# A change to a kernel

A Trainium2 kernel in raw Bass. Each change is traced through the code before it is run; then its result is given, and at the end why.

## The inputs

The reference program's inputs, by name, type and shape:

~~~text
L0_attn_x: float32 [2, 2048, 512]
L0_attn_Wq: float32 [512, 512]
L0_attn_Wk: float32 [128, 512]
L0_attn_Wv: float32 [128, 512]
L0_attn_Wo: float32 [512, 512]
L0_ffn_gate_w: float32 [8, 512]
L0_ffn_gate_b: float32 [8]
L0_ffn_bias: float32 [8]
L0_ffn_w1: float32 [8, 352, 512]
L0_ffn_b1: float32 [8, 352]
L0_ffn_w2: float32 [8, 512, 352]
L0_ffn_b2: float32 [8, 512]
L0_c: float32 [2, 512]
L0_wmod: float32 [512, 3072]
~~~

## The kernel

This version passes the check below. Parts that the changes do not touch are left out, as marked.

~~~python
from contextlib import ExitStack
import numpy as np
import concourse.bass as bass
from concourse import mybir
F32 = mybir.dt.float32
F32R = mybir.dt.float32r
I32 = mybir.dt.int32
U32 = mybir.dt.uint32
F16 = mybir.dt.float16
ALU = mybir.AluOpType
ACT = mybir.ActivationFunctionType
AX = mybir.AxisListType
P = 128
B, S, DM = 2, 2048, 512
H, G, D = 16, 4, 32
REP = H // G
C = DM // P
NB = S // P
NT = B * NB
SUP = 4
# ... lines 21 to 25 left out
E, HF = 8, 352
HC = [(0, 128), (128, 128), (256, 96)]
ROUTES = 2 * NT * P
ST = ROUTES // P + E
ROWS = ST * P
def apart(engine, sem):
    engine.sem_inc(sem, 1)
# ... lines 33 to 37 left out
    def sb(self, name, shape, dt=F32):
        return self.ctx.enter_context(self.nc.sbuf_tensor(name, shape, dt))
    def ps(self, name, shape):
        return self.ctx.enter_context(self.nc.psum_tensor(name, shape, F32))
    def sem(self, name):
        self.sems.append(self.nc.alloc_semaphore(name))
        return self.sems[-1]
# ... lines 45 to 47 left out
class LayerNorm:
# ... lines 49 to 65 left out
    def deviation(self, nc, dve, t):
# ... lines 67 to 72 left out
        nc.vector.tensor_scalar(self.var[:], self.mean[:, :, 1], EPS, None, ALU.add).then_inc(self.var_done, 1)
# ... lines 74 to 95 left out
def modulation(nc, c_t, wmod, mod_dram, rows_bc, fetch, rest_in):
    with ExitStack() as ctx:
# ... lines 98 to 115 left out
        with nc.Block() as block:
            @block.sync
            def _(sp):
# ... lines 119 to 122 left out
                def spread(rows, arrived):
                    sp.wait_ge(rows_done, rows[-1] + 1)
                    for v in rows:
                        q = 32 * (v % 4)
                        sp.dma_start(mod_dram[v], row[q:q + B, v, :]).then_inc(mod_out, 16)
# ... lines 128 to 133 left out
                sp.wait_ge(bc_in, 2 * B * 16)
# ... lines 135 to 139 left out
            def _(dve):
                dve.wait_ge(tanh_done, 1)
                nc.vector.scalar_tensor_tensor(out=act_c[:], in0=th[:], scalar=1.0, in1=ct[:],
                                               op0=ALU.add, op1=ALU.mult).then_inc(silu_step, 1)
                dve.wait_ge(silu_step, 1)
                nc.vector.tensor_scalar(act_c[:], act_c[:], 0.5, None, ALU.mult).then_inc(silu_step, 1)
                for v in range(6):
# ... lines 147 to 150 left out
                    elif v in (CA, CB):
                        nc.vector.tensor_scalar(row[q, v, :], pm[q, v, :], 1.0, None, ALU.add).then_inc(rows_done, 1)
                    else:
# ... lines 154 to 157 left out
                        nc.vector.scalar_tensor_tensor(out=mag[q, k, :], in0=sgn[q, k, :], scalar=-1.0,
                                                       in1=pm[q, v, :], op0=ALU.add, op1=ALU.mult).then_inc(row_step, 1)
# ... lines 160 to 162 left out
                        nc.vector.scalar_tensor_tensor(out=row[q, v, :], in0=sgn[q, k, :], scalar=-1.0,
                                                       in1=mag[q, k, :], op0=ALU.add, op1=ALU.mult).then_inc(rows_done, 1)
            @block.tensor
            def _(pe):
                pe.wait_ge(silu_step, 2)
                for k in range(C):
                    pe.wait_ge(w_in[k], 16)
                    for v in range(6):
                        q = 32 * (v % 4)
                        last = nc.tensor.matmul(pm[q:q + B, v, :], act_c[:, k, :], w[:, k, v * DM:(v + 1) * DM],
                                                start=(k == 0), stop=(k == C - 1), tile_position=(0, q))
                        if k == C - 1:
                            last.then_inc(mod_done, 1)
RX_P = 8
def projections(nc, x, xt, x_in, wq, wk, wv, idn, q_scale, weights_in, rest_in, rows_bc, v_all, q_dram, k_dram):
    RX, RH, RT, RO, RS = RX_P, 4, 2, 4, 2
    BODY = 2 * SUP
    ITEMS = G + 2
    PAIRS = G + 1
    with ExitStack() as ctx:
# ... lines 183 to 199 left out
        with nc.Block() as block:
            @block.sync
            def _(sp):
                sp.wait_ge(rest_in, 4 * B * 16)
                with sp.Fori(1, NT // BODY) as n:
                    for l in range(BODY):
                        sp.wait_ge(norm_done, n * BODY + l + 1)
                        sp.dma_start(xt[:, l % RX, :], x[bass.ds(n * (BODY * P) + l * P, P), :])\
                          .then_inc(x_in[l % RX], 16)
            @block.vector
            def _(dve):
                dve.sem_inc(norm_done, RX)
                dve.sem_inc(lo_done, PAIRS)
                def norm(n, l):
                    dve.wait_ge(tp_done, n * BODY + l + 1)
                    ln.centre(nc, hn[:, l % RH, :], xt[:, l % RX, :], l % SUP, row_of(rows_bc, n, CA)).then_inc(norm_done, 1)
                    dve.wait_ge(norm_done, RX + n * BODY + l + 1)
                    ln.shift(nc, hn[:, l % RH, :], l % SUP, row_of(rows_bc, n, SA)).then_inc(h_done, 1)
                def statistics(n, u):
                    for j in range(SUP):
                        l = u * SUP + j
                        dve.wait_ge(x_in[l % RX], (n + 1) * 16)
# ... lines 222 to 231 left out
                def body(n, more):
                    for u in range(2):
                        ahead = u == 0 or more
                        after = (n, 1) if u == 0 else (n + 1, 0)
                        if ahead:
                            statistics(*after)
                        for item in range(PAIRS):
                            if ahead and item < SUP:
                                norm(after[0], after[1] * SUP + item)
                            split(n, u, item)
# ... lines 242 to 248 left out
            def _(act):
                act.sem_inc(ht_done, RT)
                act.sem_inc(v_done, 1)
                for slot in range(RS):
                    act.sem_inc(stage_out[slot], 32)
# ... lines 254 to 280 left out
                def values(n, u):
                    bank = (u * ITEMS + G + 1) % RO
                    act.wait_ge(out_done, 2 * ITEMS + (n * 2 + u + 1) * ITEMS)
                    nc.scalar.activation(v_all[:, bass.ds(n * BODY + u * SUP, SUP), :],
                                         po[bank][:].rearrange("p (j c) -> p j c", c=P), ACT.Copy).then_inc(v_done, 1)
                def body(n, more):
                    for u in range(2):
                        ahead = u == 0 or more
                        after = (n, SUP) if u == 0 else (n + 1, 0)
                        if ahead:
                            ln.root(nc, act, n * 2 + u + 1)
                        for item in range(PAIRS):
                            high(n, u, item)
                            if ahead and item < SUP:
                                transposed(after[0], after[1] + item)
                        values(n, u)
# ... lines 297 to 299 left out
                with act.Fori(0, NT // BODY - 1) as n:
                    body(n, True)
                body(NT // BODY - 1, False)
# ... lines 303 to 305 left out
            def _(pe):
                pe.sem_inc(tp_done, RH)
                pe.sem_inc(out_done, 2 * ITEMS)
                pe.wait_ge(weights_in, 5 * 16)
                def transposes(n, l):
                    pe.wait_ge(h_done, n * BODY + l + 1)
                    pe.wait_ge(ht_done, n * BODY + l + 1)
                    for c in range(C):
                        last = nc.tensor.transpose(tp[l % RT][:, c, :], hn[:, l % RH, c * P:(c + 1) * P], idn[:])
                    last.then_inc(tp_done, 1)
                def project(n, u, item):
# ... lines 317 to 320 left out
                    elif item == RO - 1:
# ... lines 322 to 324 left out
                    if item <= G:
                        for c in range(C):
                            w = wq[:, c, item * P:(item + 1) * P] if item < G else wk[:, c, :]
                            last = nc.tensor.matmul(po[bank][:], w, ht[:, u, c, :], start=(c == 0), stop=(c == C - 1))
                    else:
                        for j in range(SUP):
                            for c in range(C):
                                last = nc.tensor.matmul(po[bank][:, j * P:(j + 1) * P],
                                                        ht[:, u, c, j * P:(j + 1) * P], wv[:, c, :],
                                                        start=(c == 0), stop=(c == C - 1))
                    last.then_inc(out_done, 1)
                def body(n, more):
                    for u in range(2):
                        ahead = u == 0 or more
                        after = (n, SUP) if u == 0 else (n + 1, 0)
                        pe.wait_ge(ht_done, RT + n * BODY + (u + 1) * SUP)
                        for item in range(ITEMS):
                            project(n, u, item)
                            if ahead and item < SUP:
                                transposes(after[0], after[1] + item)
                for l in range(SUP):
                    transposes(0, l)
                with pe.Fori(0, NT // BODY - 1) as n:
                    body(n, True)
                body(NT // BODY - 1, False)
# ... lines 350 to 375 left out
def attention(nc, q_dram, k_dram, o_dram, dist, ident, v_all):
# ... lines 377 to 391 left out
    with ExitStack() as ctx:
        m = Mem(nc, ctx)
        idn = m.sb("a_idn", [P, P])
# ... lines 395 to 425 left out
        with nc.Block() as block:
            @block.sync
            def _(sp):
                sp.dma_start(idn[:], ident).then_inc(const_in, 16)
# ... lines 430 to 437 left out
                def queries(load):
# ... lines 439 to 441 left out
                    for s in range(4):
                        for k, first in enumerate((NB - (l + 1) * 2, l * 2)):
                            sp.dma_start(qp[s * D:(s + 1) * D, load % 2, :, k, :].bitcast(F32),
                                         q_dram[u, s // 2, :, first * P:(first + 2) * P]
# ... lines 446 to 473 left out
            def _(dve):
                def minimum(hs):
# ... lines 476 to 488 left out
                    nc.vector.tensor_tensor_reduce(out=xs[:, n % XR, r, row:row + b - a], in0=sp_ps[hs % 2][:, 0:b - a],
                                                   in1=dst[:, off + a:off + b], scale=float(SLOPES[pair.group * REP + r]),
                                                   scalar=start, op0=ALU.add, op1=ALU.min,
# ... lines 492 to 525 left out
            def _(act):
# ... lines 527 to 535 left out
                def after(pieces):
                    for hs in pieces:
                        n, k = divmod(hs, HALVES)
                        r, h = half_of(k)
                        if h:
                            exponential(n, h - 1, r)
                def copy(n, b):
                    s = n * BLOCKS + b
                    act.wait_ge(tr_done, s + 1)
                    if s >= PR:
                        act.wait_ge(pv_done, s - PR + 1)
                    nc.scalar.activation(pt[:, s % PR, :], bank(n, b)[:], ACT.Copy).then_inc(copied["A"], 1)
                def reciprocals(n):
                    act.wait_ge(rtr_done, n + 1)
                    if n >= 2:
                        act.wait_ge(o_done, n - 1)
                    nc.scalar.activation(rt[:, n % 2, :], bank(n, "sums")[:, 0:2 * P], ACT.Copy).then_inc(rt_done, 1)
# ... lines 553 to 564 stand in the diff
                def scores(hs):
                    n, k = divmod(hs, HALVES)
                    r, h = half_of(k)
                    pair = pairs[n]
                    qb, a, b, _ = pair.part(h)
                    if k == 0:
                        if pair.pair == 0:
                            pe.wait_ge(k_in[pair.u % 2], (pair.u // 2 + 1) * 64)
                        if n % 2 == 0:
                            pe.wait_ge(q_in[pair.load % 2], (pair.load // 2 + 1) * 128)
                    if hs >= 2:
                        pe.wait_ge(min_done, hs - 1)
                    for c in range(a, b, WIDE):
                        e = min(b, c + WIDE)
                        last = nc.tensor.matmul(sp_ps[hs % 2][:, c - a:e - a],
                                                qp[:, pair.load % 2, r, h // 2, qb % 2 * P:(qb % 2 + 1) * P],
                                                kp[:, pair.u % 2, c:e], start=True, stop=True)
                    last.then_inc(qk_done, 1)
# ... lines 583 to 592 left out
                def transposes(n, b):
                    pair = pairs[n]
                    if b == 0:
                        pe.wait_ge(exp_done, n * 2 * REP + REP)
                    if b == pair.split:
                        pe.wait_ge(exp_done, (n + 1) * 2 * REP)
                    wait_bank(n, b)
                    for r in range(REP):
                        last = nc.tensor.transpose(bank(n, b)[:, r * P:(r + 1) * P],
                                                   xs[:, n % XR, r, b * P:(b + 1) * P], idn[:])
                    last.then_inc(tr_done, 1)
                def products(n, b):
# ... lines 605 to 610 left out
                    for r in range(REP):
                        last = nc.tensor.matmul(op[r * D:(r + 1) * D, small, :],
# ... lines 613 to 616 left out
                    last.then_inc(pv_done, 1)
                def reciprocals(n):
                    pe.wait_ge(recw_done, n + 1)
                    wait_bank(n, "sums")
                    for k in range(2):
                        last = nc.tensor.transpose(bank(n, "sums")[:, k * P:(k + 1) * P],
                                                   recw[:, n % 2, k * REP:(k + 1) * REP, :].rearrange("p r d -> p (r d)"),
                                                   idn[:])
                    last.then_inc(rtr_done, 1)
                for hs in range(LEAD):
                    scores(hs)
                for n in range(PAIRS):
                    for b in range(BLOCKS):
                        transposes(n, b)
                        if b == 12:
                            reciprocals(n)
# ... lines 633 to 639 left out
def mix_and_gate(nc, x, o_dram, wo_t, gate_w_t, gate_b, gate_bias, ident, rows_bc, top_v, top_i, out, h2_dram,
                 fetch):
    RX, RH, RT, RO, RP = 8, 4, 2, 8, 4
    LEAD = SUP + RP - 1
    BODY = 2 * SUP
    with ExitStack() as ctx:
        m = Mem(nc, ctx)
        idn = m.sb("g_idn", [P, P])
        wo = m.sb("g_wo", [P, B * G, DM])
# ... lines 649 to 652 left out
        xt = m.sb("g_xt", [P, RX, DM])
# ... lines 654 to 657 left out
        index = m.sb("g_index", [P, 2, 8], U32)
# ... lines 659 to 667 left out
        x_in = [m.sem(f"gx_in{k}") for k in range(RX)]
# ... lines 669 to 682 left out
        with nc.Block() as block:
            @block.sync
            def _(sp):
                sp.dma_start(wo[:, 0:G, :], wo_t.rearrange("(g p) n -> p g n", p=P)).then_inc(wo_in, 16)
                sp.dma_start(wo[:, G:2 * G, :], wo_t.rearrange("(g p) n -> p g n", p=P)).then_inc(wo_in, 16)
                sp.dma_start(idn[:], ident).then_inc(const_in, 16)
# ... lines 689 to 691 left out
                def load(n, l):
                    k = n * BODY + l
                    sp.wait_ge(proj_done, k + 1)
                    sp.dma_start(ot[:, l % RO, :, :],
                                 o_dram[bass.ds(n // 2 * G, G), bass.ds(n % 2 * BODY + l, 1), :, :]
# ... lines 697 to 699 left out
                    sp.dma_start(xt[:, l % RX, :], x[bass.ds(k * P, P), :]).then_inc(x_in[l % RX], 16)
                with sp.Fori(0, NT // BODY) as n:
# ... lines 702 to 705 left out
            def _(pe):
                pe.sem_inc(proj_done, RO)
                pe.sem_inc(tp_done, RH)
                pe.sem_inc(gate_done, RT)
                pe.wait_ge(const_in, 4 * 16)
                pe.wait_ge(wo_scaled, B * G)
                def project(n, l):
# ... lines 713 to 715 left out
                    for g in range(G):
                        w = wo[:, bass.ds(n // 2 * G + g, 1), :].rearrange("p o n -> p (o n)")
                        last = nc.tensor.matmul(pp[l % RP][:], ot[:, l % RO, g, :], w, start=(g == 0), stop=(g == G - 1))
                    last.then_inc(proj_done, 1)
                def transposes(n, l):
                    k = n * BODY + l
                    pe.wait_ge(h_done, k + 1)
                    pe.wait_ge(ht_done, k + 1)
                    for c in range(C):
                        last = nc.tensor.transpose(tp[l % RT][:, c, :], hn[:, l % RH, c * P:(c + 1) * P], idn[:])
                    last.then_inc(tp_done, 1)
                def gate(n, l):
# ... lines 728 to 730 left out
                    for c in range(C):
                        last = nc.tensor.matmul(pg[l % 2][:, 0:E], ht[:, l % RT, c, :], gw[:, c, :],
                                                start=(c == 0), stop=(c == C - 1))
                    last.then_inc(gate_done, 1)
                def body(n, more):
                    for l in range(BODY):
                        transposes(n, l)
                        if l + LEAD < BODY:
                            project(n, l + LEAD)
                        elif more:
                            project(n + 1, l + LEAD - BODY)
                        gate(n, l)
                for l in range(LEAD):
                    project(0, l)
                with pe.Fori(0, NT // BODY - 1) as n:
                    body(n, True)
                body(NT // BODY - 1, False)
            @block.vector
            def _(dve):
                dve.sem_inc(x1_done, RP)
                dve.sem_inc(norm_done, RX)
                dve.sem_inc(score_done, 2)
                dve.wait_ge(wo_in, 2 * 16)
                for b in range(B):
# ... lines 755 to 758 left out
                nc.vector.tensor_tensor(gbs[:], gb[:, 0, :], gb[:, 1, :], ALU.add).then_inc(gbs_done, 1)
                dve.wait_ge(gbs_done, 1)
                def residual(n, l):
                    k = n * BODY + l
                    dve.wait_ge(x_in[l % RX], (n + 1) * 16)
                    dve.wait_ge(proj_done, RO + k + 1)
                    nc.vector.tensor_tensor(xt[:, l % RX, :], pp[l % RP][:], xt[:, l % RX, :], ALU.add).then_inc(x1_done, 1)
                    dve.wait_ge(x1_done, RP + k + 1)
                    ln.statistics(nc, xt[:, l % RX, :], l % SUP)
                def norm(n, l):
# ... lines 769 to 771 left out
                    ln.centre(nc, hn[:, l % RH, :], xt[:, l % RX, :], l % SUP, row_of(rows_bc, n, CB)).then_inc(norm_done, 1)
                    dve.wait_ge(norm_done, RX + k + 1)
                    ln.shift(nc, hn[:, l % RH, :], l % SUP, row_of(rows_bc, n, SB)).then_inc(h_done, 1)
                def choose(n, l):
# ... lines 776 to 778 left out
                    nc.vector.tensor_tensor(score[:, s, :], pg[s][:, 0:E], gbs[:], ALU.add).then_inc(score_done, 1)
# ... lines 780 to 786 left out
                    nc.vector.tensor_copy(top_v[:, bass.ds(k, 1), :], best[:, s:s + 1, 0:2]).then_inc(kept_v, 1)
                    nc.vector.tensor_copy(top_i[:, bass.ds(k, 1), :], index[:, s:s + 1, 0:2]).then_inc(kept_i, 1)
                def body(n, more):
                    for u in range(2):
                        ahead = u == 0 or more
                        after = (n, SUP) if u == 0 else (n + 1, 0)
                        if ahead:
                            for j in range(SUP):
                                residual(after[0], after[1] + j)
                            ln.deviation(nc, dve, n * 2 + u + 1)
                        for j in range(SUP):
                            if ahead:
                                norm(after[0], after[1] + j)
                            choose(n, u * SUP + j)
# ... lines 801 to 805 left out
                with dve.Fori(0, NT // BODY - 1) as n:
                    body(n, True)
                body(NT // BODY - 1, False)
# ... lines 809 to 811 left out
            def _(act):
                act.sem_inc(ht_done, RT)
                for landed in x1_out + h_out:
                    act.sem_inc(landed, 16)
                def transposed(n, l):
# ... lines 817 to 821 left out
                    act.dma_start(out[bass.ds(k * P, P), :], xt[:, l % RX, :]).then_inc(x1_out[l % RX], 16)
                    act.wait_ge(h_done, k + 1)
                    act.dma_start(h2_dram[bass.ds(k * P, P), :], hn[:, l % RH, :]).then_inc(h_out[l % RH], 16)
                def body(n, more):
                    for u in range(2):
                        for j in range(SUP):
                            transposed(n, u * SUP + j)
                            if j == 0 and (u == 0 or more):
                                ln.root(nc, act, n * 2 + u + 1)
                ln.root(nc, act, 0)
                with act.Fori(0, NT // BODY - 1) as n:
                    body(n, True)
                body(NT // BODY - 1, False)
# ... lines 835 to 838 left out
def route(nc, top_v, top_i, before, experts, tile_start, slot_number, row_step, positions, ident, tile_expert,
          slot_token, slot_row, weight_dram, fetch):
    TILES = 3
    LOTS = ST // TILES
    RUNS = NT * E // P
    RL, LEAD = 4, 3
    N = NT * E
    with ExitStack() as ctx:
# ... lines 847 to 850 left out
        starts = m.sb("r_starts", [P, ST])
# ... lines 852 to 858 left out
        weights = m.sb("r_weights", [P, NT, B, E])
# ... lines 860 to 864 left out
        expert_f = m.sb("r_expert_f", [P, ST])
# ... lines 866 to 868 left out
        idn = m.sb("r_idn", [P, P])
        number = m.sb("r_number", [P, ST])
        between = m.sb("r_between", [P, ST])
        pos = m.sb("r_pos", [P, TILES * P])
        first = m.sb("r_first", [P, E, NT])
# ... lines 874 to 907 left out
        with nc.Block() as block:
            @block.sync
            def _(sp):
# ... lines 911 to 915 left out
                sp.dma_start(idn[:], ident).then_inc(const_in, 16)
                sp.dma_start(first_step[:], row_step).then_inc(const_in, 16)
                fetch(sp)
                sp.wait_ge(weights_done, B)
# ... lines 920 to 923 left out
            def _(pe):
                pe.sem_inc(pick_done, RL)
# ... lines 926 to 932 left out
                for c in range(RUNS):
                    nc.tensor.transpose(turned[:, c, :], step_row[:, c * P:(c + 1) * P], idn[:])
                    last = nc.tensor.transpose(turned[:, RUNS + c, :],
                                               first[:].rearrange("p e t -> p (e t)")[:, c * P:(c + 1) * P], idn[:])
                last.then_inc(turn_done, 1)
                def pick(n, l):
# ... lines 939 to 941 left out
                    for t in range(TILES):
                        for c in range(RUNS):
                            last = nc.tensor.matmul(picked[l][:, t * (P + 1):(t + 1) * (P + 1)],
                                                    begun[:, l, c, t * P:(t + 1) * P], runs[:, c, :],
                                                    start=(c == 0), stop=(c == RUNS - 1))
                    last.then_inc(pick_done, 1)
                with pe.Fori(0, LOTS // RL) as n:
# ... lines 949 to 951 left out
            def _(act):
# ... lines 953 to 955 left out
                with act.Fori(0, LOTS // RL) as n:
                    for l in range(RL):
                        k = n * RL + l
                        act.wait_ge(pick_done, RL + k + 1)
                        for t in range(TILES):
                            nc.scalar.activation(signs[:, l, t, :], picked[l][:, t * (P + 1):t * (P + 1) + P], ACT.Sign,
                                                 scale=-1.0, bias=between[:, bass.ds(k * TILES + t, 1)],
                                                 accum_out=balance[:, l, t:t + 1]).then_inc(count_done, 1)
            @block.vector
            def _(dve):
                dve.sem_inc(token_done, RL)
# ... lines 967 to 974 left out
                nc.vector.tensor_scalar(between[:], number[:], 0.5, None, ALU.add).then_inc(between_done, 1)
# ... lines 976 to 978 left out
                nc.vector.tensor_tensor(both[:], mask[0][:], mask[1][:], ALU.add).then_inc(both_done, 1)
# ... lines 980 to 982 left out
                for e in range(E):
                    last = nc.vector.tensor_tensor_scan(out=upto[:, :, e], data0=ones[:, 0:NT], data1=count[:, :, e],
                                                        initial=0.0, op0=ALU.mult, op1=ALU.add)
                    then(last)
                then(nc.vector.tensor_scalar(padded_i[:], upto[:, NT - 1, :], float(P - 1), None, ALU.add))
                then(nc.vector.tensor_scalar(padded_i[:], padded_i[:], 7, 7, ALU.arith_shift_right, ALU.arith_shift_left))
                then(nc.vector.tensor_copy(padded[:], padded_i[:]))
                then(nc.vector.tensor_tensor_scan(out=ends[:], data0=ones[:, 0:E], data1=padded[:], initial=0.0,
                                                  op0=ALU.mult, op1=ALU.add))
                then(nc.vector.tensor_tensor(begins[:], ends[:], padded[:], ALU.subtract))
                then(nc.vector.tensor_tensor(place[:], upto[:], count[:], ALU.subtract))
                then(nc.vector.tensor_tensor(place[:], place[:], begins[:].unsqueeze(1).broadcast_to([P, NT, E]), ALU.add))
                by_run = first[:].rearrange("p e t -> p t e")
                then(nc.vector.tensor_copy(by_run, place[:]))
                dve.wait_ge(ranked, 1)
                then(nc.vector.tensor_tensor(place[:], rank_ps[:], place[:], ALU.add))
                then(nc.vector.tensor_tensor(upto_token[:].rearrange("p e t -> p t e"), place[:], both[:], ALU.add))
# ... lines 1000 to 1003 left out
                for e in range(1, E - 1):
                    then(nc.vector.scalar_tensor_tensor(out=expert_f[:], in0=starts[:], scalar=ends[:, e:e + 1],
                                                        in1=expert_f[:], op0=ALU.is_ge, op1=ALU.add))
                then(nc.vector.tensor_copy(tile_expert[:], expert_f[:]))
                dve.wait_ge(ratio_done, 1)
                then(nc.vector.tensor_scalar(one_more[:], ratio[:], 1.0, None, ALU.add))
# ... lines 1010 to 1016 left out
                for b in range(B):
                    t = slice(b * NB, (b + 1) * NB)
                    nc.vector.tensor_tensor(weights[:, t, b, :], weighted[:, t, :], mask[1][:, t, :],
                                            ALU.add).then_inc(weights_done, 1)
# ... lines 1021 to 1027 left out
                def begin(n, l):
                    k = n * RL + l
                    dve.wait_ge(pick_done, k + 1)
                    for c in range(RUNS):
                        nc.vector.tensor_scalar(begun[:, l, c, :], pos[:], run_start[:, c, bass.ds(k, 1)], None,
                                                ALU.is_ge).then_inc(begun_done, 1)
                def find(n, l):
# ... lines 1035 to 1037 left out
                    nc.vector.scalar_tensor_tensor(out=token[:, l, :], in0=balance[:, l, :], scalar=0.5,
                                                   in1=run[:, :, P], op0=ALU.mult, op1=ALU.add).then_inc(token_done, 1)
                    dve.wait_ge(token_done, RL + k + 1)
                    nc.vector.tensor_scalar(slot_token[:, bass.ds(k * TILES, TILES)], token[:, l, :],
                                            float(P // 2), float(NT * P - 1), ALU.add, ALU.min).then_inc(kept, 1)
# ... lines 1043 to 1045 left out
                    nc.vector.scalar_tensor_tensor(out=slot_row[:, bass.ds(k * TILES, TILES)], in0=token[:, l, :],
                                                   scalar=float(P // 2), in1=beyond[:, l, :], op0=ALU.add,
                                                   op1=ALU.add).then_inc(row_kept, 1)
                def body(n, more):
                    for l in range(RL):
                        if l + LEAD < RL:
                            begin(n, l + LEAD)
                        elif more:
                            begin(n + 1, l + LEAD - RL)
                        find(n, l)
                for l in range(LEAD):
                    begin(0, l)
                with dve.Fori(0, LOTS // RL - 1) as n:
                    body(n, True)
                body(LOTS // RL - 1, False)
                dve.wait_ge(kept, LOTS)
# ... lines 1062 to 1068 stand in the diff
        idn = m.sb("e_idn", [P, P])
        xt = m.sb("e_xt", [P, RX, DM])
        xtt = m.sb("e_xtt", [P, 2, C, P])
        z = m.sb("e_z", [P, 2, HF])
        th = m.sb("e_th", [P, 2, HF])
        hz = m.sb("e_hz", [P, 2, PADH])
# ... lines 1075 to 1081 stand in the diff
        tx = [m.ps(f"e_tx{k}", [P, C, P]) for k in range(2)]
        thp = [m.ps(f"e_th{k}", [P, PADH]) for k in range(2)]
        pz = [m.ps(f"e_pz{k}", [P, DM]) for k in range(2)]
        py = [m.ps(f"e_py{k}", [P, DM]) for k in range(2)]
        idn_in = m.sem("e_idn_in")
        x_in = [m.sem(f"ex_in{k}") for k in range(RX)]
        tx_done = m.sem("tx_done")
        xtt_done = m.sem("xtt_done")
        up_done = m.sem("up_done")
        z_done = m.sem("z_done")
        tanh_done = m.sem("e_tanh_done")
        pad_set = m.sem("pad_set")
        hz_done = m.sem("hz_done")
        th_done = m.sem("th_done")
        hzt_done = m.sem("hzt_done")
        down_done = m.sem("down_done")
# ... lines 1098 to 1111 stand in the diff
                pe.sem_inc(up_done, 2)
                pe.sem_inc(th_done, 2)
                pe.sem_inc(down_done, 2)
                pe.wait_ge(idn_in, 16)
# ... lines 1116 to 1129 stand in the diff
                    for c in range(C):
                        last = nc.tensor.matmul(pz[l % 2][:, 0:HF], xtt[:, l % 2, c, :], w1[:, c, bass.ds(e * HF, HF)],
# ... lines 1132 to 1145 stand in the diff
                    for c in range(len(HC)):
                        last = nc.tensor.matmul(py[l % 2][:], hzt[:, l % 2, c * P:(c + 1) * P], w2[:, c, bass.ds(e * DM, DM)],
# ... lines 1148 to 1212 stand in the diff
                                            ALU.add).then_inc(z_done, 1)
                    dve.wait_ge(tanh_done, k + 1)
# ... lines 1215 to 1222 stand in the diff
                                                   in1=b2[:, bass.ds(e * DM, DM)], op0=ALU.mult,
                                                   op1=ALU.add).then_inc(bias_done, 1)
                    dve.wait_ge(weight_in[l], (n + 1) * 16)
                    dve.wait_ge(bias_done, 2 + k + 1)
                    for b in range(B):
                        nc.vector.scalar_tensor_tensor(out=part[:, b, :], in0=yb[:],
# ... lines 1229 to 1289 stand in the diff
        return nc.dram_tensor(name, shape, F32, kind="Internal").ap()
    mod_dram = scratch("mod_dram", (6, B, DM))
    q_dram = scratch("q_dram", (UNITS, 2, P, S))
    k_dram = scratch("k_dram", (B, 2, P, S))
    o_dram = scratch("o_dram", (UNITS, NB, P, P))
    h2_dram = scratch("h2_dram", (NT * P, DM))
    weight_dram = scratch("weight_dram", (NT * P, B * E))
    with ExitStack() as ctx:
        m = Mem(nc, ctx)
        rows_bc = m.sb("rows_bc", [P, B, 6, DM])
        with nc.sbuf_tensor("v_all", [P, NT, P], F32) as v_all:
            with ExitStack() as inner:
                w = Mem(nc, inner)
                wq = w.sb("p_wq", [P, C, DM])
                wk = w.sb("p_wk", [P, C, P])
                wv = w.sb("p_wv", [P, C, P])
                idn = w.sb("p_idn", [P, P])
                q_scale = w.sb("p_q_scale", [P, G])
                xt = w.sb("p_xt", [P, RX_P, DM])
                weights_in = w.sem("weights_in")
                rest_in = w.sem("rest_in")
                x_in = [w.sem(f"x_in{k}") for k in range(RX_P)]
                def fetch(sp):
                    for k in range(SUP):
                        sp.dma_start(xt[:, k, :], x[k * P:(k + 1) * P, :]).then_inc(x_in[k], 16)
                    sp.dma_start(idn[:], ident).then_inc(weights_in, 16)
                    sp.dma_start(q_scale[:], q_scales).then_inc(weights_in, 16)
                    for weight, src in ((wq, wq_t), (wk, wk_t), (wv, wv_t)):
                        sp.dma_start(weight[:], src.rearrange("(k p) n -> p k n", p=P)).then_inc(weights_in, 16)
                    for k in range(SUP, RX_P):
                        sp.dma_start(xt[:, k, :], x[k * P:(k + 1) * P, :]).then_inc(x_in[k], 16)
                modulation(nc, c_t, wmod, mod_dram, rows_bc, fetch, rest_in)
                projections(nc, x, xt, x_in, wq, wk, wv, idn, q_scale, weights_in, rest_in, rows_bc, v_all, q_dram, k_dram)
# ... lines 1323 to 1325 left out
        tile_expert = m.sb("tile_expert", [P, ST], I32)
        slot_token = m.sb("slot_token", [P, ST], U32)
        slot_row = m.sb("slot_row", [P, ST], U32)
        with ExitStack() as inner:
# ... lines 1330 to 1336 left out
            def fetch_up(sp, n):
                sp.dma_start(w1[:, bass.ds(n, 1), :], w1_t[bass.ds(n * P, P), :].unsqueeze(1)).then_inc(w_in, 16)
# ... lines 1339 to 1348 left out
            mix_and_gate(nc, x, o_dram, wo_t, gate_w_t, gate_b, gate_bias, ident, rows_bc, top_v, top_i,
                         out, h2_dram, fetch_up)
            route(nc, top_v, top_i, before, experts, tile_start, slot_number, row_step, positions, ident,
                  tile_expert, slot_token, slot_row, weight_dram, fetch_down)
            run_experts(nc, ident, w1, w2, b1_bc, b2_bc, weights_in, tile_expert, slot_token, slot_row, rows_bc,
                        h2_dram, weight_dram, out)
def kernel(L0_attn_x, L0_attn_Wq, L0_attn_Wk, L0_attn_Wv, L0_attn_Wo, L0_ffn_gate_w, L0_ffn_gate_b, L0_ffn_bias,
# ... lines 1356 to 1363 left out
    dist = np.where(d >= 0, np.sqrt(np.maximum(d, 0).astype(np.float32)), np.float32(1e32)).astype(np.float32)
    q_scales = (QSCALE / SLOPES.astype(np.float64)).astype(np.float32).reshape(G, REP)
    q_scales = np.ascontiguousarray(np.repeat(q_scales, D, axis=1).T)
    first = np.tile(np.arange(NT) * P, E)
    step = np.diff(first, prepend=0).astype(np.float32)
    ins = {
# ... lines 1370 to 1380 left out
        "tile_start": np.broadcast_to(np.arange(ST, dtype=np.float32) * P, (P, ST)).copy(),
        "slot_number": (p + np.arange(ST)[None, :] * P).astype(np.float32),
# ... lines 1383 to 1391 left out
    return r.results[0]["out"][:NT * P].reshape(B, S, DM)
~~~

## The check

Each version is built for the chip and then run in the instruction-level simulator with its race detector on. The run must end, and the outputs must be finite and agree with the reference within bounds. A version can fail by a data race, a semaphore race, a deadlock, NaN or inf, wrong values, a read of memory that it has not written, or a refusal by the build. The simulator fills memory that was never written with NaN and refuses most reads of bytes that still belong to an earlier tile.

## Change 1, to the kernel above

~~~diff
--- before.py
+++ after.py
@@ -553,12 +553,12 @@
                 after(range(LEAD))
                 for n in range(PAIRS):
                     for b in range(BLOCKS):
+                        if b == 13:
+                            reciprocals(n)
                         if DRAINER[b] == "A":
                             copy(n, b)
                         if n or b:
                             after(pieces_of(n * BLOCKS + b - 1))
-                        if b == 13:
-                            reciprocals(n)
             @block.tensor
             def _(pe):
                 pe.wait_ge(const_in, 2 * 16)
@@ -1062,7 +1062,9 @@
                 dve.wait_ge(row_kept, LOTS)
 def run_experts(nc, ident, w1, w2, b1, b2, weights_in, tile_expert, slot_token, slot_row, rows_bc, h2_dram,
                 weight_dram, out):
-    RX, RY = 4, 2
+    RX, RY, RW = 4, 2, 8
+    BODY = 8
+    LAST = ST // BODY - 1
     PADH = len(HC) * P
     with ExitStack() as ctx:
         m = Mem(nc, ctx)
@@ -1075,7 +1077,7 @@
         hzt = m.sb("e_hzt", [P, 2, PADH])
         where = m.sb("e_where", [P, RX], U32)
         goal = m.sb("e_goal", [P, RX], U32)
-        weight = m.sb("e_weight", [P, RX, B * E])
+        weight = m.sb("e_weight", [P, RW, B * E])
         yb = m.sb("e_yb", [P, DM])
         part = m.sb("e_part", [P, B, DM])
         ys = m.sb("e_ys", [P, RY, DM])
@@ -1098,14 +1100,17 @@
         y_done = m.sem("y_done")
         where_done = m.sem("e_where_done")
         goal_done = m.sem("e_goal_done")
-        weight_in = [m.sem(f"weight_in{k}") for k in range(RX)]
+        weight_in = [m.sem(f"weight_in{k}") for k in range(RW)]
         bias_done = m.sem("e_bias_done")
         part_done = m.sem("e_part_done")
         y_out = m.sem("y_out")
+        def ahead(n, l, by):
+            return (n, l + by) if l + by < BODY else (n + 1, l + by - BODY)
         with nc.Block() as block:
             @block.sync
             def _(sp):
                 sp.dma_start(idn[:], ident).then_inc(idn_in, 16)
+                sp.wait_ge(y_out, ST * 16)
             @block.tensor
             def _(pe):
                 pe.sem_inc(tx_done, RX)
@@ -1116,14 +1121,14 @@
                 for s in weights_in:
                     pe.wait_ge(*s)
                 def transposes(n, l):
-                    k = n * RX + l
-                    pe.wait_ge(x_in[l], (n + 1) * 16)
+                    k = n * BODY + l
+                    pe.wait_ge(x_in[l % RX], (n * (BODY // RX) + l // RX + 1) * 16)
                     pe.wait_ge(xtt_done, k + 1)
                     for c in range(C):
-                        last = nc.tensor.transpose(tx[l % 2][:, c, :], xt[:, l, c * P:(c + 1) * P], idn[:])
+                        last = nc.tensor.transpose(tx[l % 2][:, c, :], xt[:, l % RX, c * P:(c + 1) * P], idn[:])
                     last.then_inc(tx_done, 1)
                 def up(n, l):
-                    k = n * RX + l
+                    k = n * BODY + l
                     e = nc.tensor.value_load(tile_expert[0:1, bass.ds(k, 1)], min_val=0, max_val=E - 1)
                     pe.wait_ge(xtt_done, 2 + k + 1)
                     pe.wait_ge(z_done, k + 1)
@@ -1132,14 +1137,14 @@
                                                 start=(c == 0), stop=(c == C - 1))
                     last.then_inc(up_done, 1)
                 def turn(n, l):
-                    k = n * RX + l
+                    k = n * BODY + l
                     pe.wait_ge(hz_done, 2 + k + 1)
                     pe.wait_ge(hzt_done, k + 1)
                     for c in range(len(HC)):
                         last = nc.tensor.transpose(thp[l % 2][:, c * P:(c + 1) * P], hz[:, l % 2, c * P:(c + 1) * P], idn[:])
                     last.then_inc(th_done, 1)
                 def down(n, l):
-                    k = n * RX + l
+                    k = n * BODY + l
                     e = nc.tensor.value_load(tile_expert[0:1, bass.ds(k, 1)], min_val=0, max_val=E - 1)
                     pe.wait_ge(hzt_done, 2 + k + 1)
                     pe.wait_ge(bias_done, k + 1)
@@ -1148,65 +1153,62 @@
                                                 start=(c == 0), stop=(c == len(HC) - 1))
                     last.then_inc(down_done, 1)
                 def body(n, more):
-                    for l in range(RX):
-                        ahead = l < RX - 1 or more
-                        after = (n, l + 1) if l < RX - 1 else (n + 1, 0)
-                        if ahead:
-                            transposes(*after)
+                    for l in range(BODY):
                         turn(n, l)
-                        if ahead:
-                            up(*after)
+                        if l < BODY - 2 or more:
+                            transposes(*ahead(n, l, 2))
+                        if l < BODY - 1 or more:
+                            up(*ahead(n, l, 1))
                         down(n, l)
                 transposes(0, 0)
+                transposes(0, 1)
                 up(0, 0)
-                with pe.Fori(0, ST // RX - 1) as n:
+                with pe.Fori(0, LAST) as n:
                     body(n, True)
-                body(ST // RX - 1, False)
+                body(LAST, False)
             @block.scalar
             def _(act):
                 act.sem_inc(xtt_done, 2)
                 act.sem_inc(hzt_done, 2)
                 def input_copy(n, l):
-                    k = n * RX + l
+                    k = n * BODY + l
                     act.wait_ge(tx_done, RX + k + 1)
                     act.wait_ge(up_done, k + 1)
                     nc.scalar.activation(xtt[:, l % 2, :, :], tx[l % 2][:], ACT.Copy).then_inc(xtt_done, 1)
                 def hidden_copy(n, l):
-                    k = n * RX + l
+                    k = n * BODY + l
                     act.wait_ge(th_done, 2 + k + 1)
                     act.wait_ge(down_done, k + 1)
                     nc.scalar.activation(hzt[:, l % 2, :], thp[l % 2][:], ACT.Copy).then_inc(hzt_done, 1)
                 def tanh(n, l):
-                    k = n * RX + l
+                    k = n * BODY + l
                     act.wait_ge(z_done, 2 + k + 1)
                     act.wait_ge(hz_done, k + 1)
                     nc.scalar.activation(th[:, l % 2, :], z[:, l % 2, :], ACT.Tanh, scale=0.5).then_inc(tanh_done, 1)
                 def body(n, more):
-                    for l in range(RX):
-                        ahead = l < RX - 1 or more
-                        after = (n, l + 1) if l < RX - 1 else (n + 1, 0)
-                        if ahead:
-                            input_copy(*after)
+                    for l in range(BODY):
                         hidden_copy(n, l)
-                        if ahead:
-                            tanh(*after)
+                        if l < BODY - 2 or more:
+                            input_copy(*ahead(n, l, 2))
+                        if l < BODY - 1 or more:
+                            tanh(*ahead(n, l, 1))
                 input_copy(0, 0)
+                input_copy(0, 1)
                 tanh(0, 0)
-                with act.Fori(0, ST // RX - 1) as n:
+                with act.Fori(0, LAST) as n:
                     body(n, True)
-                body(ST // RX - 1, False)
+                body(LAST, False)
             @block.vector
             def _(dve):
                 dve.sem_inc(z_done, 2)
                 dve.sem_inc(bias_done, 2)
-                dve.sem_inc(y_done, RX)
                 dve.sem_inc(hz_done, 2)
                 nc.vector.memset(hz[:, :, HF:PADH], 0.0).then_inc(pad_set, 1)
                 dve.wait_ge(pad_set, 1)
                 for s in weights_in:
                     dve.wait_ge(*s)
                 def hidden(n, l):
-                    k = n * RX + l
+                    k = n * BODY + l
                     e = nc.vector.value_load(tile_expert[0:1, bass.ds(k, 1)], min_val=0, max_val=E - 1)
                     dve.wait_ge(up_done, 2 + k + 1)
                     nc.vector.tensor_tensor(z[:, l % 2, :], pz[l % 2][:, 0:HF], b1[:, bass.ds(e * HF, HF)],
@@ -1215,8 +1217,8 @@
                     dve.wait_ge(th_done, k + 1)
                     nc.vector.scalar_tensor_tensor(out=hz[:, l % 2, 0:HF], in0=th[:, l % 2, :], scalar=1.0,
                                                    in1=z[:, l % 2, :], op0=ALU.add, op1=ALU.mult).then_inc(hz_done, 1)
-                def output(n, l):
-                    k = n * RX + l
+                def output(n, l, first):
+                    k = n * BODY + l
                     e = nc.vector.value_load(tile_expert[0:1, bass.ds(k, 1)], min_val=0, max_val=E - 1)
                     dve.wait_ge(down_done, 2 + k + 1)
                     nc.vector.scalar_tensor_tensor(out=yb[:], in0=py[l % 2][:], scalar=0.5,
@@ -1229,61 +1231,57 @@
                                                        scalar=weight[:, l, bass.ds(e + b * E, 1)],
                                                        in1=rows_bc[:, b, GB, :], op0=ALU.mult,
                                                        op1=ALU.mult).then_inc(part_done, 1)
-                    if RY <= l or not isinstance(n, int) or n:
+                    if l >= RY or not first:
                         dve.wait_ge(y_out, (k - RY + 1) * 16)
                     dve.wait_ge(part_done, (k + 1) * B)
                     nc.vector.tensor_tensor(ys[:, l % RY, :], part[:, 0, :], part[:, 1, :], ALU.add).then_inc(y_done, 1)
-                def body(n, more):
-                    for l in range(RX):
-                        if l < RX - 1:
-                            hidden(n, l + 1)
-                        elif more:
-                            hidden(n + 1, 0)
-                        output(n, l)
+                def body(n, more, first):
+                    for l in range(BODY):
+                        if l < BODY - 1 or more:
+                            hidden(*ahead(n, l, 1))
+                        output(n, l, first)
                 hidden(0, 0)
-                body(0, True)
-                with dve.Fori(1, ST // RX - 1) as n:
-                    body(n, True)
-                body(ST // RX - 1, False)
+                body(0, True, True)
+                with dve.Fori(1, LAST) as n:
+                    body(n, True, False)
+                body(LAST, False, False)
             @block.gpsimd
             def _(pool):
                 def gather(n, l):
-                    k = n * RX + l
+                    k = n * BODY + l
                     pool.wait_ge(tx_done, k + 1)
-                    pool.wait_ge(y_done, k + 1)
                     apart(pool, m.passed)
-                    nc.gpsimd.tensor_copy(where[:, l:l + 1], slot_token[:, bass.ds(k, 1)]).then_inc(where_done, 1)
+                    nc.gpsimd.tensor_copy(where[:, l % RX:l % RX + 1], slot_token[:, bass.ds(k, 1)]).then_inc(where_done, 1)
                     pool.wait_ge(where_done, k + 1)
                     apart(pool, m.passed)
-                    pool.indirect_dma_start(xt[:, l, :], None, h2_dram,
-                                            bass.IndirectOffsetOnAxis(ap=where[:, l:l + 1], axis=0),
-                                            bounds_check=NT * P - 1, oob_is_err=False).then_inc(x_in[l], 16)
+                    pool.indirect_dma_start(xt[:, l % RX, :], None, h2_dram,
+                                            bass.IndirectOffsetOnAxis(ap=where[:, l % RX:l % RX + 1], axis=0),
+                                            bounds_check=NT * P - 1, oob_is_err=False).then_inc(x_in[l % RX], 16)
                     pool.indirect_dma_start(weight[:, l, :], None, weight_dram,
-                                            bass.IndirectOffsetOnAxis(ap=where[:, l:l + 1], axis=0),
+                                            bass.IndirectOffsetOnAxis(ap=where[:, l % RX:l % RX + 1], axis=0),
                                             bounds_check=NT * P - 1, oob_is_err=False).then_inc(weight_in[l], 16)
-                def add(n, l):
-                    k = n * RX + l
-                    if l or not isinstance(n, int) or n:
+                def add(n, l, first):
+                    k = n * BODY + l
+                    nc.gpsimd.tensor_copy(goal[:, l % RX:l % RX + 1], slot_row[:, bass.ds(k, 1)]).then_inc(goal_done, 1)
+                    pool.wait_ge(goal_done, k + 1)
+                    pool.wait_ge(y_done, k + 1)
+                    if l or not first:
                         pool.wait_ge(y_out, k * 16)
-                    nc.gpsimd.tensor_copy(goal[:, l:l + 1], slot_row[:, bass.ds(k, 1)]).then_inc(goal_done, 1)
-                    pool.wait_ge(y_done, RX + k + 1)
-                    pool.wait_ge(goal_done, k + 1)
                     apart(pool, m.passed)
-                    pool.indirect_dma_start(out, bass.IndirectOffsetOnAxis(ap=goal[:, l:l + 1], axis=0),
+                    pool.indirect_dma_start(out, bass.IndirectOffsetOnAxis(ap=goal[:, l % RX:l % RX + 1], axis=0),
                                             ys[:, l % RY, :], None, bounds_check=(NT + 1) * P - 1, oob_is_err=True,
                                             compute_op=ALU.add).then_inc(y_out, 16)
+                def body(n, more, first):
+                    for l in range(BODY):
+                        if l < BODY - RX or more:
+                            gather(*ahead(n, l, RX))
+                        add(n, l, first)
                 for l in range(RX):
                     gather(0, l)
-                for l in range(RX):
-                    add(0, l)
-                    gather(1, l)
-                with pool.Fori(1, ST // RX - 1) as n:
-                    for l in range(RX):
-                        add(n, l)
-                        gather(n + 1, l)
-                for l in range(RX):
-                    add(ST // RX - 1, l)
-                pool.wait_ge(y_out, ST * 16)
+                body(0, True, True)
+                with pool.Fori(1, LAST) as n:
+                    body(n, True, False)
+                body(LAST, False, False)
 def build(nc, x, wq_t, wk_t, wv_t, wo_t, gate_w_t, gate_b, gate_bias, w1_t, b1, w2_t, b2, c_t, wmod,
           ident, before, experts, tile_start, slot_number, row_step, positions, dist, q_scales, out):
     def scratch(name, shape):
~~~

### Trace

1. The hunks in order.
 - Attention, ACT: `reciprocals(n)` moves ahead of `copy(n, 13)` and `after(...)` at `b == 13`.
 - `run_experts` constants: `RW = 8`, `BODY = 8`, `LAST = ST // BODY - 1`. `weight` and `weight_in` grow from 4 to 8 slots.
 - New helper `ahead`. SP gains `sp.wait_ge(y_out, ST * 16)`.
 - PE: `x_in[l % RX]` with a new count. Transposes now run two tiles ahead, after `turn`.
 - ACT: `input_copy` runs two ahead, after `hidden_copy`.
 - DVE: the `y_done` pre-increment goes, and `first` is a flag.
 - Pool: `gather` loses its `y_done` wait. `add` copies `goal` before its `y_out` wait. `gather(k+4)` now stands before `add(k)`. The final `y_out` wait goes.

2. Trip counts. ROUTES = 2·32·128 = 8192, so ST = 64 + 8 = 72, 72/8 = 9 and LAST = 8. PE and ACT run n = 0..7 and then 8. DVE and Pool run 0, 1..7, 8. The last k is 8·8+7 = 71. With `more` False, transposes stop at l = 5 (tile 71), `up` at l = 6 (tile 71) and gathers at l = 3 (tile 71). Gathers total 4 + 64 + 4 = 72. All counts close.

3. Attention. Can ACT wait on `rtr_done` for something it issues only later? PE issues `reciprocals(n)` right after `transposes(n, 12)`, before block 13's transposes. `copy(n, 13)` waits for block 13's transposes, which come later on PE, so it cannot feed the reciprocals. The exponentials in `after(pieces_of(n*BLOCKS+12))` now follow the wait. They would matter only if `recw_done` for pair n needed them. PE waits for all of pair n's exponentials at `b == pair.split`. The definitions of `pieces_of`, `split` and the PE score order are left out, so this is not fully closed. Nothing printed shows a cycle, and the new ACT order matches PE's order (12, sums, 13). `rt` keeps its `o_done` wait.

4. PE against ACT, tile k in the middle.
 - `turn(k)` needs `hz_done >= k+3`, which is hidden(k), and `hzt_done >= k+1`, which with the initial 2 is hidden_copy(k-2).
 - T(k+2) needs `xtt_done >= k+3`: input_copy(k), so `tx[k%2]` is drained.
 - input_copy(k+2) needs `up_done >= k+3`: with the initial 2, up(k) has read `xtt[k%2]`.
 - U(k+1) needs `xtt_done >= k+4`, input_copy(k+1), and `z_done >= k+2`, which is z(k-1), the previous reader of that `pz` slot.
 - down(k) needs hidden_copy(k) and bias(k-2).
 
 ACT issues hidden_copy(k), input_copy(k+2), tanh(k+1). Their producers turn(k), T(k+2), U(k+1) stand on PE in that order, and down(k) last needs only hidden_copy(k). No cycle appears. At the start T0, T1, U0 face input_copy 0, input_copy 1, tanh 0. T1 needs `xtt_done >= 2`, the initial value, and input_copy(1) needs `up_done >= 2`, also initial. Closed.

5. DVE: hidden(k+1), then output(k). hidden(k+1) needs up(k+1) and tanh(k+1), both independent of down(k). `hz` needs `th_done >= k+2`, with the initial 2 turn(k-1). `z[(k+1)%2]` was read by tanh(k-1), which hidden(k-1) already awaited, and last by hidden(k-1)'s own `scalar_tensor_tensor`, which turn(k-1) awaited through `hz_done` before up(k+1). `th` is protected by tanh's `hz_done` wait. Closed.

6. `x_in` counts. Tile k = 8n+l waits for (2n + l//4 + 1)·16: tile 4 gives 32 on `x_in[0]`, tile 8 gives 48, tile 71 gives (16+1+1)·16 = 288 = 18·16, and slot 3 receives 18 gathers. gather(k+4) waits `tx_done >= k+5`, initial 4, so T(k) is complete before `xt[k%4]` is rewritten and before the semaphore is raised again. Two increments are never outstanding on one slot.

7. `weight` slots. gather(k+4) writes slot (k+4)%8, last read by output(k-4). Pool has passed add(k-1), whose `y_done >= k` implies output(k-1). The reader is finished, and its `weight_in` wait has passed. `(n + 1) * 16` fits one gather per slot per body. Closed even without the removed wait.

8. `ys` and `y_out`. `y_done` starts at 0, and add(k) waits for k+1, the output of tile k. add(k) also waits `y_out >= 16k`, so accumulating DMAs into `out` are serial. output(k) waits 16(k-1), which means adds 0..k-2 have landed and `ys[k%2]` is free. For k = 0, 1 the wait is skipped, and both slots are fresh. SP's wait for 1152 covers the last add.

9. `goal[:, k%4]` is written before add(k)'s `y_out` wait. add(k-1) already waited 16(k-1), so DMAs through k-2 are complete. The slot's old user is k-4. Closed.

10. `where[:, k%4]`, rewritten by gather(k+4). Its readers are the `xt` DMA and the `weight` DMA of tile k. The first is closed by `tx_done`. Previously the second was closed by `y_done` (output(k) waits `weight_in`). That wait is gone, and add(k) now follows the gather, so only output(k-1) is known complete. Can the weight DMA of tile k still read `where` when the copy lands?

11. Following step 10 further: output(k-1) waits for down(k-1), and on PE T(k+1) stands before down(k-1). T(k+1) waits for all 16 of the `x_in` increment of gather(k+1). That DMA is issued on the same Pool queue after the weight DMA of tile k. The Trainium skill's DMA page says a SWDGE DMA posts its +1 from all 16 engines, each landing only after every earlier write from that engine. So the weight DMA's writes have landed before gather(k+4) starts, and its offsets must have been consumed. For the prologue, k = 0: gather(4) comes before any add. It waits `tx_done >= 5`, that is T(0), which proves only the x gather of tile 0.

12. For k = 0 the remaining order comes from Pool: gather(1), (2), (3) each issue a `tensor_copy` after the weight DMA of tile 0 and wait for `where_done`. SWDGE descriptors are generated by the Pool's Q7 cores in queue order, so the offsets of tile 0 are consumed by the time those later copies complete, if descriptor generation reads them. A detector that attributes the offset read to the DMA's completion would report this place. The Trainium skill does not say when the offsets are read. This is a residual risk rather than a shown fault.

13. Operands and names. `ahead` is a function in `run_experts`, and the local variables with that name are removed there. `weight` grows by 4·16·4 = 256 bytes per partition, and four semaphores are added. `value_load` is called more often because bodies are longer, but the register handling is not printed.

14. Weighing. Every changed ring closes by a counted wait except the read of `where` by the weight DMA, ordered by Pool queue order and, from the second tile's steady state, by `x_in` of the next gather. The riskiest access is `where[:, l % RX:l % RX + 1]` in gather(4). The closing line is `pool.wait_ge(where_done, k + 1)` of gathers 1 to 3, together with `tx_done`. A pass is the likelier outcome, with a data race there as the alternative.

Verdict before the run: it passes the check (chance of passing: 66 in 100).

### Result

The version failed with a data race.

~~~text
RaceCondition: Single-core race (core 0)
WRITE(e_where) without proper synchronization with prior op READ(e_where) that updates weight_in0 to 16, but this WRITE only waited on weight_in0 >= 0 since its last clear or decrement (228 increments before that are not counted).
Prior Instruction I-28611 :  PL DMACopy out=[dt.float32@e_weight_set:[[128, 128], [1, 16]]] in=[dt.float32@weight_dram_set:[[16, 4096], [1, 16]], dt.uint32@e_where_set:[[4, 128], [1, 1]], R[Pool_val_4095_28609]] queue=qPoolDynamic mode=Copy oob_is_err=False cce_op=AluOpType.bypass single_packet=False ant_dge_precooked=False  update:S[weight_in0]+=16
Current Instruction I-28647 :  PL TensorCopy out=[dt.uint32@e_where_set:[[4, 128], [1, 1]]] in=[dt.uint32@slot_token_set+4:[[72, 128], [1, 1]]]  update:S[e_where_done]++1
Prior Instruction Traceback:
  File
~~~

## Trying a fix

Steps 10 and 12 already found it: I-28647, `tensor_copy` in gather(4), rewrites `where` column 0 while tile 0's weight DMA, I-28611, may still read it. Its 16 on `weight_in0` is unawaited; removing gather's `y_done` wait exposed this. The patch waits for that count before every reuse.

~~~diff
--- before.py
+++ after.py
@@ -1275,4 +1275,5 @@
                     for l in range(BODY):
                         if l < BODY - RX or more:
+                            pool.wait_ge(weight_in[l], (n + 1) * 16)
                             gather(*ahead(n, l, RX))
                         add(n, l, first)
~~~

Before gather(k+4), Pool now waits for tile k's weight DMA: slot l, count (n + 1) * 16, the same pair that DVE awaits. `tx_done` covers the other reader. The DMA was issued earlier and depends on nothing later, so no cycle arises, and the slot's next increment is issued after the wait. No space is added. A second fault hidden behind this one, in the `goal` or `y_out` order, is the remaining risk; both close when recounted. Chance of passing: 88 in 100.

The patched version passed the check.

The pass confirms that a wait on `weight_in[l]` for tile k's count closes the reuse of `where`; the patched version was not run on a chip. This is a cure and keeps the early gathers, but each now holds Pool until tile k's weight rows have landed. "removing gather's `y_done` wait exposed this" is half the truth: the earlier order `add(0, l)`, `gather(1, l)` gave the same proof, so the move was needed too.

## Why change 1 failed

The deciding rule is how the check reads a DMA: the read of its offset tile ends with its own completion count, which Pool can see directly or through an engine that has seen it.

Two paths gave that before the change. `gather` waited for `y_done`, and `add` of tile k, with its own `y_done` wait, stood before the gather of tile k+4. Either proved `output` of tile k, which had waited for its weights. The change took away both.

Harm on a chip is unclear: the Trainium skill's DMA page has Q7 cores building the descriptors, and gives the completion semaphore as the ordering an author can rely on.

The trace in hindsight. Step 12 went wrong. It foresaw the detector's objection, then called it "a residual risk rather than a shown fault" because of Pool queue order. That rests on an assumption about when the offsets are read, which the step itself marks with "if descriptor generation reads them".

Step 14 then named `where_done` as the closing line, though it counts only the copies into `where`, and no DMA's read of it. Step 11 infers the weight DMA's end from the next tile's `x_in`, a different semaphore, and says itself that this does not cover tile 4's gather. That gap was enough to expect a failure, since one unordered pair fails the run.

Step 7 holds for `weight`, which has 8 slots; `where` had kept 4.

To carry over. When a wait is removed and a gather moves earlier, list every DMA that reads the offset tile and find, for each, a proof that this DMA is complete, such as a wait chain to its own semaphore, before the offsets are rewritten. Deepening the ring of the gathered data does not deepen the ring of its offsets.
